# A change to a kernel

A Trainium2 kernel in raw Bass. Each change is traced through the code before it is run; then its result is given, and at the end why.

## The inputs

From the reference program:

~~~python
kernel_name = 'mk_seq_postln_d1_jaxref_r8_6734e9'
~~~

The reference program's inputs, by name, type and shape:

~~~text
L0_attn_x: float32 [8, 256, 128]
L0_attn_Wq: float32 [128, 128]
L0_attn_bq: float32 [128]
L0_attn_Wk: float32 [128, 8]
L0_attn_bk: float32 [8]
L0_attn_Wv: float32 [128, 8]
L0_attn_bv: float32 [8]
L0_attn_Wo: float32 [128, 128]
L0_attn_bo: float32 [128]
L0_ffn_g1: float32 [128]
L0_ffn_g2: float32 [128]
L0_ffn_wq: float32 [128, 1024]
L0_ffn_wk: float32 [128, 256]
L0_ffn_wv: float32 [128, 256]
L0_ffn_wo: float32 [1024, 128]
L0_ffn_router_w: float32 [128, 8]
L0_ffn_router_b: float32 [8]
L0_ffn_w1: float32 [8, 128, 256]
L0_ffn_w2: float32 [8, 128, 256]
L0_ffn_w3: float32 [8, 256, 128]
~~~

## The kernel

This version passes the check below. Parts that the changes do not touch are left out, as marked.

~~~python
from contextlib import ExitStack
import numpy as np
import concourse.bass as bass
from concourse import mybir
F32 = mybir.dt.float32
F32R = mybir.dt.float32r
BF16 = mybir.dt.bfloat16
ALU = mybir.AluOpType
ACT = mybir.ActivationFunctionType
AX = mybir.AxisListType
P = 128
NB, T, C = 8, 256, 128
NT = T // P
NTILES = NB * NT
H = 16
DA = C // H
DB = 64
HKV = 4
G = H // HKV
E, HID = 8, 256
CAP = NB * T // E
# ... lines 22 to 35 stand in the diff
BLOCKS = {DIAG0: (0, 0), OFF: (0, 1), DIAG1: (1, 1)}
CHUNKS = [(DIAG0, 0), (DIAG0, 1), (OFF, 0), (DIAG1, 0), (OFF, 1), (DIAG1, 1)]
KINDS_A = [DIAG0, OFF, DIAG1]
CHUNKS_A = [(kind, half) for kind in KINDS_A for half in range(2)]
NCH = len(CHUNKS)
ORDER = [("TA", "tv0"), ("TA", "tv1"), ("MA", "am0"), ("MA", "am1"), ("MB", "bm0"), ("MB", "bm1"),
# ... lines 42 to 48 left out
         ("PA", "qkv"), ("TB", "xfT"), ("SA", "av0"), ("PB", "r00"), ("PB", "r01"), ("PB", "r02"), ("TB", "lg"),
         ("PB", "r10"), ("PB", "r11"), ("PB", "r12"), ("SA", "av1"),
# ... lines 51 to 59 stand in the diff
    def __init__(self, banks):
        self.banks, self.at = banks, {}
        for step in range(FIRST, NB):
            for stage, name in ORDER:
# ... lines 64 to 79 stand in the diff
        return self.at[step, name] % self.banks
    def full(self, step, name):
# ... lines 82 to 84 left out
RING = Ring(4)
# ... lines 86 to 96 left out
    sb = np.concatenate([-np.sin(ang), np.sin(ang)], -1)
# ... lines 98 to 103 left out
    before = np.tile(np.tri(E, k=-1, dtype=np.float32).reshape(1, -1), (P, 1))
# ... lines 105 to 116 left out
CF_ID, CF_ROT, CF_IOTA, CF_DOWN, CF_ONES = 0, P, P + ROT, P + ROT + E, P + ROT + 2 * E
# ... lines 118 to 125 left out
E_A, E_B = len(CHUNKS_A), len(CHUNKS)
RG = P // 4
NROW = 3 * DA
# ... lines 129 to 132 left out
def build(nc, x, Wq, bq, Wk, bk, Wv, bv, Wo, bo, g1, g2, wq, wk, wv, wo, router_w, router_b,
          w1, w2, w3, cf, cb, out):
    with ExitStack() as ctx:
        inv_dram = nc.dram_tensor("inv_dram", (2 * H, P), F32, kind="Internal").ap()
        xs_dram = nc.dram_tensor("xs_dram", (ROWS + NB * T, C), F32, kind="Internal").ap()
        ys_dram = [nc.dram_tensor(f"ys_dram{i}", (P * n + 1, C), F32, kind="Internal").ap()
                   for i, n in enumerate(COUNT)]
        def rows(dram, lo, hi):
            return dram[P * lo:P * hi, :].rearrange("(t p) c -> p t c", p=P)
        def sb(name, shape, dt=F32):
            return ctx.enter_context(nc.sbuf_tensor(name, shape, dt))
        def psum(name, shape):
            return ctx.enter_context(nc.psum_tensor(name, shape, F32))
        def sem(name):
            return ctx.enter_context(nc.semaphore(name))
        ps_st = psum("ps_st", [P, 2, 2, 512])
        ps_r = psum("ps_r", [P, RING.banks, 512])
# ... lines 150 to 157 left out
        down = cft[:, CF_DOWN:CF_DOWN + E]
        spare = cft[:, CF_SPARE:CF_SPARE + NTILES]
        full_tiles = cft[:, CF_FULL:CF_FULL + 4]
        before = cft[:, CF_BEFORE:CF_BEFORE + E * E].rearrange("p (e f) -> p e f", e=E)
# ... lines 162 to 181 left out
        xf_all = x_all
# ... lines 183 to 194 left out
        pt = sb("pt", [P, 4, H, P])
# ... lines 196 to 210 left out
        vb = [sb(f"vb{u}", [P, NT, HKV, DB]) for u in range(2)]
        pvb = [sb(f"pvb{u}", [P, HKV // 2, NT, 512]) for u in range(2)]
        smb = sb("smb", [P, NT, 512])
# ... lines 214 to 226 left out
        ysb = flat_q[:, COUNT[0] * C:COUNT[0] * C + 4 * C].rearrange("p (a t c) -> p a t c", a=2, c=C)
# ... lines 228 to 234 left out
        oT = sb("oT", [P, HKV // 2, NT, G, P])
# ... lines 236 to 240 left out
        xf = sb("xf", [P, NT, C])
        xfT = sb("xfT", [P, T])
# ... lines 243 to 259 left out
        chosen = sb("chosen", [P, NTILES, E], BF16)
        over = late[:, 832:832 + 4 * E].rearrange("p (e j) -> p e j", e=E)
        pref = late[:, 864:864 + E * E].rearrange("p (e f) -> p e f", e=E)
        ended = late[:, 928:928 + COUNT[0] * E]
# ... lines 264 to 269 stand in the diff
        carrier = sb("carrier", [P, 1])
        map_in, share_in, keep_in = sem("map_in"), sem("share_in"), sem("keep_in")
        ch_in = sem("ch_in")
# ... lines 273 to 275 left out
        prod_e = sem("prod_e")
        hid_in = sem("hid_in")
# ... lines 278 to 284 stand in the diff
        wb_in = sem("wb_in")
        w12_in, w3_in = sem("w12_in"), sem("w3_in")
# ... lines 287 to 291 left out
        free = [sem(f"free{b}") for b in range(RING.banks)]
        sc_a, sc_b = sem("sc_a"), sem("sc_b")
        probs_a, probs_b = sem("probs_a"), sem("probs_b")
# ... lines 295 to 307 left out
        b_dma = sem("b_dma")
        inv_in = sem("inv_in")
        oT_in = sem("oT_in")
# ... lines 311 to 315 left out
        z_in = sem("z_in")
# ... lines 317 to 330 left out
        def emptied(eng, s, name):
            eng.wait_ge(free[RING.bank(s, name)], RING.freed(s, name) + 1)
# ... lines 333 to 337 left out
        def _(sp):
# ... lines 339 to 356 left out
            def divisors(s):
# ... lines 358 to 360 left out
                for b in range(2):
                    nc.sync.dma_start(oT[DB * b:DB * (b + 1)].rearrange("p k t g c -> p (k t g c)"),
                                      inv_dram[H * b:H * (b + 1), :].rearrange("(o h) c -> o (h c)", o=1)
                                      .broadcast_to([DB, H * P])) \
                        .then_inc(b_dma, 16)
            def row_of_max_a(s, t):
                emptied(sp, s, f"nm{t}")
                rows = qta[NROW::RG, :, P * t:P * (t + 1)]
                nc.sync.dma_start(rows.bitcast(F32), nega[t][:, :].bitcast(F32)).then_inc(r_dma[t], 16)
            for s in range(FIRST, NB):
                on = stages(s)
                if s + AHEAD["TA"] == NB:
                    sp.wait_ge(x1_in, NB)
# ... lines 374 to 391 left out
            sp.wait_ge(oT_in, 1 + NB - 1)
            nc.sync.dma_start(w3s, w3.rearrange("e (k p) c -> p e k c", p=P)).then_inc(w3_in, 16)
# ... lines 394 to 406 stand in the diff
                                  z_all[:, lo:hi, :]).then_inc(out_dma, 16)
            sp.wait_ge(out_dma, 16 * len(FINAL))
        @block.gpsimd
        def _(pool):
# ... lines 411 to 413 left out
            nc.gpsimd.memset(oT[:, 0, 0, 0, 0:1], 0.0).then_inc(oT_in, 1)
# ... lines 415 to 421 left out
            for u in range(2):
                ins = nc.gpsimd.memset(va[u][:, :, DA:DA + 1], 1.0)
            ins.then_inc(prep, 1)
            pool.wait_ge(c_in, C_IN)
            nc.gpsimd.tensor_copy(nrow[:, :, :].rearrange("p h (t c) -> p (h t) c", t=NT),
                                  kmask.unsqueeze(1).broadcast_to([P, H * NT, P])).then_inc(prep, 1)
# ... lines 428 to 440 left out
            def add_rotary(s, t):
                for i in range(3):
                    emptied(pool, s, f"p{t}{i}")
                    w = 512 if i < 2 else HKV * DB
                    part = qkr[:, t, 512 * i:512 * i + w]
                    nc.gpsimd.tensor_tensor(part, part, prod[:, (3 * t + i) % 2, 0:w], ALU.add).then_inc(add_in, 1)
            def scatter(i, lo, hi, src):
                pool.wait_ge(sc_in, i + 1)
                pool.wait_ge(z_dma, 48)
                for k in range(lo, hi):
                    nc.gpsimd.indirect_dma_start(xs_dram[:, :], bass.IndirectOffsetOnAxis(sidx[:, k:k + 1], 0),
                                                 src[:, k - lo, :], None).then_inc(sc_dma, 16)
            def keep_inputs(lo, hi, src):
                for k in range(lo, hi):
                    ins = nc.gpsimd.tensor_tensor(src[:, k - lo, :], src[:, k - lo, :],
                                                  wx[:, k:k + 1].broadcast_to([P, C]), ALU.mult)
                ins.then_inc(keep_in, 1)
            def gather(k, i, f):
                nc.gpsimd.indirect_dma_start(yg[i][:, k - PASSES[i][0], :], None, ys_dram[i][:, :],
# ... lines 460 to 466 stand in the diff
                            oT[:, k], pvb[1 - u][:, k, :, :].rearrange("p t (g c) -> p t g c", g=G), oT[:, k], ALU.mult)
                    ins.then_inc(oT_in, 1)
# ... lines 469 to 477 left out
                if "PB" in on:
                    pool.wait_ge(add_in, 6 * (s + 2) + 6)
                    if "SB" in on:
                        pool.wait_ge(full, RING.full(s, "sm1"))
# ... lines 482 to 486 left out
                if "TB" in on:
                    pool.wait_ge(xf_in, m + 1)
                    nc.gpsimd.tensor_copy(xf_all[:, NT * m:NT * (m + 1), :], xf[:, :, :]).then_inc(xfa_in, 1)
            lo, hi = PASSES[0]
            pool.wait_ge(sc_dma, 16 * (hi - lo))
            pool.wait_ge(share_in, 1)
# ... lines 493 to 515 stand in the diff
        def _(pe):
            order = iter(RING.at)
            def fill(s, name):
                assert next(order) == (s, name)
                b, f = RING.bank(s, name), RING.freed(s, name)
                if f > 0:
                    pe.wait_ge(free[b], f)
# ... lines 523 to 545 left out
            def scores_a(s, c):
                n = s + AHEAD["SA"]
                kind = KINDS_A[c]
                kt, qt = BLOCKS[kind]
# ... lines 550 to 557 left out
                for a in range(4):
                    rows = slice(RG * a, RG * a + NROW + 1)
# ... lines 560 to 632 left out
            def project_out(s):
                for t in range(NT):
                    o = fill(s, f"bo{t}")
                    if t == 0:
                        pe.wait_ge(oT_in, 1 + s)
# ... lines 638 to 655 left out
            def counts(part):
                lo, hi = PARTS[part]
                pe.wait_ge(oh_in, part + 1)
                fill(NB - (part == 0), f"cnt{part}")
                o = counted(part)
                nc.tensor.matmul(o, tri, oh_b[:, :, lo:hi, :], start=True, stop=False, skip_group_check=True)
                for i in range(hi - 1):
                    first = max(lo, i + 1)
                    mm = nc.tensor.matmul(o[:, :, first - lo:, :], cbt[:, CB_ONES:CB_ONES + P],
                                          oh_b[:, :, i, :].unsqueeze(2).broadcast_to([P, 2, hi - first, E]),
                                          start=False, stop=i == hi - 2, skip_group_check=True)
# ... lines 667 to 673 stand in the diff
                                 skip_group_check=True)
                for k in range(lo, hi):
                    mm = nc.tensor.matmul(o[:, k - lo + 1:, :], cbt[:, CB_ONES:CB_ONES + P],
                                          chosen[:, k, :].unsqueeze(1).broadcast_to([P, hi - k, E]),
                                          start=False, stop=k == hi - 1, skip_group_check=True)
                mm.then_inc(full, 1)
            def wide_weights(s, qt):
                for k in range(HKV // 2):
                    o = fill(s, f"ws{qt}{k}")
                    blocks = [DIAG0] if qt == 0 else [OFF, DIAG1]
                    for j, kind in enumerate(blocks):
                        for b in range(2):
# ... lines 686 to 690 left out
            def scores(s, pair):
# ... lines 692 to 696 left out
                for c, o in zip(chunks, banks):
                    kind, half = CHUNKS[c]
                    kt, qt = BLOCKS[kind]
                    if c < 2:
                        pe.wait_ge(probs_a, E_A * min(s + AHEAD["SA"] - 1, NB - 1) + (E_A - 1 + c))
                    if s or c > 1:
                        pe.wait_ge(probs_b, E_B * s + (c - 1))
# ... lines 704 to 707 left out
                for c, o in zip(chunks, banks):
                    kind, half = CHUNKS[c]
                    kt, qt = BLOCKS[kind]
                    kk, qq = slice(P * kt, P * (kt + 1)), slice(P * qt, P * (qt + 1))
                    for kl, ql in ((False, False), (True, False), (False, True)):
                        for b in range(2):
                            rows = slice(DB * b, DB * (b + 1))
# ... lines 715 to 735 left out
            def values(s, i):
                if "SB" not in stages(s):
                    return
                qt, pair = i // 2, i % 2
                o = fill(s, f"bv{i}")
                pe.wait_ge(probs_b, s * E_B + (1, 2, 4, NCH)[i])
                blocks = [(DIAG0, 0)] if qt == 0 else [(OFF, 0), (DIAG1, 1)]
                for j, (kind, kt) in enumerate(blocks):
                    for b in range(2):
                        hk = 2 * pair + b
                        mm = nc.tensor.matmul(o[DB * b:DB * (b + 1), :], vb[s % 2][:, kt, hk, :],
                                              pt_b(kind)[:, G * hk:G * (hk + 1), :], start=j == 0,
                                              stop=j == len(blocks) - 1, tile_position=(0, DB * b))
                mm.then_inc(full, 1)
            def weights(s, qt):
                if "SB" not in stages(s):
                    return
                if s == NB - 1:
                    wide_weights(s, qt)
                    return
                o = fill(s, f"sm{qt}")
                blocks = [DIAG0] if qt == 0 else [OFF, DIAG1]
                for j, kind in enumerate(blocks):
                    for hk in range(HKV):
                        mm = nc.tensor.matmul(o[RG * hk:RG * (hk + 1), :], ones_f[:, 0:RG],
                                              pt_b(kind)[:, G * hk:G * (hk + 1), :], start=j == 0,
                                              stop=j == len(blocks) - 1, tile_position=(0, RG * hk))
                mm.then_inc(full, 1)
# ... lines 764 to 778 left out
            def step(s):
# ... lines 780 to 801 left out
                if s == NB - 1:
                    counts(0)
                maxima_a(s, 2, 4)
                if "TA" in on:
                    project_out_a(s)
# ... lines 807 to 818 stand in the diff
                if "PB" in on:
                    pe.wait_ge(xn_in, s + AHEAD["PB"] + 1)
                    turn_x(s, "bx", xn)
                if "TB" in on:
                    project_out(s)
                maxima_a(s, 8, 10)
# ... lines 825 to 832 stand in the diff
                if "PB" in on:
# ... lines 834 to 863 left out
            def turn_slots(n, i, g):
                for k, (lo, hi) in enumerate(CHUNKS_X[i]):
                    if lo <= g[0] < hi:
                        pe.wait_ge(xe_in[i][k], 16)
                o = fill(NB, f"xg{n}")
                for t, tile in enumerate(g):
# ... lines 870 to 878 stand in the diff
                    expert.update(zip(tiles, at))
            def up(n, i, g):
                emptied(pe, NB, f"xg{n}")
                if n > 1:
                    pe.wait_ge(prod_e, n - 1)
                for t, tile in enumerate(g):
                    mm = nc.tensor.matmul(ps_st[:, n % 2, t, :], xgT[n % 2][:, P * t:P * (t + 1)],
                                          w12_flat[:, bass.ds(expert[tile] * 2, 2 * HID)], start=True, stop=True)
                mm.then_inc(up_full, 1)
            def turn_hidden(n, g):
                pe.wait_ge(hid_in, n + 1)
                o = fill(NB, f"ht{n}").rearrange("p (t k c) -> p t k c", t=2, k=HK)
                for t in range(len(g)):
                    for k in range(HK):
                        mm = nc.tensor.transpose(o[:, t, k, :], hid[:, n % 2, t, P * k:P * (k + 1)], ident)
                mm.then_inc(full, 1)
            def down(n, g):
                emptied(pe, NB, f"ht{n}")
                o = fill(NB, f"dn{n}")
                for t, tile in enumerate(g):
                    at = expert.pop(tile)
                    for k in range(HK):
# ... lines 901 to 910 stand in the diff
                        project_out(NB)
                    if name == "xfT":
                        turn_tokens(NB)
                    if name == "lg":
                        logits(NB)
# ... lines 916 to 942 stand in the diff
                nc.vector.tensor_tensor(root.a[:, :], root.r0[:, :], root.r0[:, :], ALU.mult).then_inc(chain, 1)
# ... lines 944 to 946 left out
                nc.vector.tensor_scalar(root.a[:, :], root.a[:, :], -0.5, 1.5, ALU.mult, ALU.add).then_inc(chain, 1)
# ... lines 948 to 950 left out
            def mean_square(src, root, chain, at, var):
                for t in range(NT):
                    nc.vector.tensor_tensor_reduce(junk[:, t, :], src[:, t, :], src[:, t, :], 1.0, 0.0, ALU.mult,
                                                   ALU.add, root.ss[:, t:t + 1]).then_inc(chain, 1)
# ... lines 955 to 958 left out
            def reduce_rows(s, name, lo, hi, heads_of):
                for i in range(lo, hi):
                    b = filled(dve, s, f"{name}{i}")
                    nc.vector.tensor_reduce(heads_of(i), ps_r[:, b, :].rearrange("p (h k) -> p h k", h=4 if i < 4 else 2),
                                            AX.X, ALU.max).then_inc(free[b], 1)
# ... lines 964 to 975 left out
            def rotate_a(s):
# ... lines 977 to 986 left out
                half = DA // 2
# ... lines 988 to 1025 left out
            def layernorm_a(s):
# ... lines 1027 to 1029 left out
                for t in range(NT):
                    ins = nc.vector.tensor_scalar(x1_all[:, NT * m + t, :], y_a[:, t, :], mv[:, t, 0:1],
# ... lines 1032 to 1034 left out
            def rotate(s, t):
                n = s + AHEAD["PB"]
                for i in range(3):
# ... lines 1038 to 1044 left out
                    half = DB // 2
# ... lines 1046 to 1057 left out
            def split(s, t):
                u, n = s % 2, s + AHEAD["PB"]
                for i in range(3):
# ... lines 1061 to 1064 left out
                    if i < 2:
                        ins = nc.vector.tensor_tensor(qlo[u][:, 4 * i:4 * i + 4, cols], src,
                                                      qhi[u][:, 4 * i:4 * i + 4, cols].bitcast(F32), ALU.subtract)
                    else:
                        for k in range(2):
                            half = slice(DB * k, DB * (k + 1))
                            ins = nc.vector.tensor_tensor(klo[u][half, :, cols], src[half, 0:2],
                                                          kdiag[u][half, :, k, cols].bitcast(F32), ALU.subtract)
                    ins.then_inc(free[b], 1)
            def invert(s):
                dve.wait_ge(s_dma, 32 * s)
                nc.vector.reciprocal(sums[:, :], sums[:, :]).then_inc(inv_sb, 1)
            def step(s):
# ... lines 1078 to 1087 left out
                if s == NB - 1:
                    first_choices(0)
                    admit(0)
# ... lines 1091 to 1097 stand in the diff
                maxima(s, 2, 4)
                if "TA" in on:
# ... lines 1100 to 1105 left out
                if "PB" in on:
                    dve.wait_ge(r0_p, n + 1)
                    newton(root_p, chain_p, CHAIN_B * n + 2)
                    for t in range(NT):
                        ins = nc.vector.scalar_tensor_tensor(xn[:, t, :], x1[:, t, :], root_p.r[:, t:t + 1],
                                                             g1b[:, :], ALU.mult, ALU.mult)
                    ins.then_inc(xn_in, 1)
# ... lines 1113 to 1121 left out
                if "TB" in on:
# ... lines 1123 to 1126 left out
                    for t in range(NT):
                        ins = nc.vector.scalar_tensor_tensor(xf[:, t, :], y[:, t, :], root_t.r[:, t:t + 1],
                                                             g2b[:, :], ALU.mult, ALU.mult)
                    ins.then_inc(xf_in, 1)
# ... lines 1131 to 1135 left out
                    rotate_a(s)
                if "PB" in on:
                    split(s, 0)
                if s == NB - 1:
                    divide_values(s, 0)
                if "TB" in on:
                    take_logits(s, m)
                if "PB" in on:
                    split(s, 1)
            at = [0]
            def link(ins):
                at[0] += 1
# ... lines 1148 to 1168 stand in the diff
                    link(ins)
                else:
                    ins.then_inc(oT_in, 1)
            def residual(s, m):
                for t in range(NT):
                    b = filled(dve, s, f"bo{t}")
                    TT(y[:, t, :], ps_r[:, b, 0:C], x1_all[:, NT * m + t, :], ALU.add).then_inc(free[b], 1)
                for t in range(NT):
                    emptied(dve, s, f"bo{t}")
                TT(z_all[:, NT * m:NT * (m + 1), :], x1_all[:, NT * m:NT * (m + 1), :], y[:, :, :], ALU.add) \
                    .then_inc(z_in, 1)
            def take_logits(s, m):
                b = filled(dve, s, "lg")
                V.tensor_copy(lg_all[:, NT * m:NT * (m + 1), :],
                              ps_r[:, b, 0:NT * E].rearrange("p (t e) -> p t e", t=NT)).then_inc(free[b], 1)
            def first_choices(part):
# ... lines 1185 to 1191 stand in the diff
                    link(TT(rt[:, 0, here], src, top[:, k, here].unsqueeze(2).broadcast_to([P, n, E]), ALU.is_equal))
                    link(TT(rt[:, 0, here], rt[:, 0, here], down.unsqueeze(1).broadcast_to([P, n, E]), ALU.mult))
                    link(V.tensor_reduce(ru[:, 0, here], rt[:, 0, here], AX.X, ALU.max))
                    link(TT(oh[:, k, here], rt[:, 0, here], ru[:, 0, here].unsqueeze(2).broadcast_to([P, n, E]),
# ... lines 1196 to 1201 left out
                TT(ru[:, 1, here], top[:, 1, here], top[:, 0, here], ALU.subtract).then_inc(oh_in, 1)
            def admit(part):
                lo, hi = PARTS[part]
                n = hi - lo
                here = slice(lo, hi)
                s = NB - (part == 0)
                b = filled(dve, s, f"cnt{part}")
                V.tensor_copy(rt[:, :, here], counted(part)).then_inc(free[b], 1)
                emptied(dve, s, f"cnt{part}")
                link(TT(rv[:, here], rt[:, 0, here], rt[:, 1, here], ALU.add))
                for k, seen in enumerate((rt[:, 0, here], rv[:, here])):
                    link(V.scalar_tensor_tensor(oh[:, k, here], seen, float(CAP), oh[:, k, here], ALU.is_lt, ALU.mult))
                for k in range(2):
                    link(TT(rt[:, k, here], oh[:, k, here], iota.unsqueeze(1).broadcast_to([P, n, E]), ALU.mult))
                link(TT(rv[:, here], rt[:, 0, here], rt[:, 1, here], ALU.max))
                link(V.tensor_reduce(slot[:, 0, here], rv[:, here], AX.X, ALU.max))
                TT(chosen[:, here], iota.unsqueeze(1).broadcast_to([P, n, E]),
                   slot[:, 0, here].unsqueeze(2).broadcast_to([P, n, E]), ALU.is_equal).then_inc(ch_in, 1)
            def shares(lo, hi, count):
                here = slice(lo, hi)
                dve.wait_ge(e_in, count)
# ... lines 1223 to 1227 left out
                link(TT(score[:, :, here], score[:, :, here], fits[:, :, here], ALU.subtract))
                link(TT(wy[:, here], fits[:, 0, here], fits[:, 1, here], ALU.add))
                TT(wx[:, here], score[:, 0, here], score[:, 1, here], ALU.add).then_inc(share_in, 1)
            def slots(i):
# ... lines 1232 to 1238 stand in the diff
                        full_tiles.unsqueeze(1).broadcast_to([P, E, 4]), ALU.is_gt))
                link(V.tensor_reduce(held, over[:, :, :], AX.X, ALU.add))
                link(TT(pref[:, :, :], held.unsqueeze(1).broadcast_to([P, E, E]), before, ALU.mult))
                link(V.tensor_reduce(first, pref[:, :, :], AX.X, ALU.add))
                link(V.tensor_scalar(last, first, float(P), float(P * START[i]), ALU.mult, ALU.add))
                TT(rt[:, 0, here], ranked(i)[:, 0:n, :], last.unsqueeze(1).broadcast_to([P, n, E]), ALU.add) \
                    .then_inc(free[b], 1)
# ... lines 1246 to 1256 left out
                V.tensor_scalar(tmap[:, START[i]:START[i] + count], ahead[:, 0:count], float(E - 1), float(HID),
                                ALU.min, ALU.mult).then_inc(map_in, 1)
# ... lines 1259 to 1263 left out
                step(s)
            def newton_root(v, a, r):
# ... lines 1266 to 1276 stand in the diff
                    dve.wait_ge(hid_in, n - 1)
                t = len(g)
                TT(gated[:, n % 2, 0:t, :], asb[:, n % 2, 0:t, :], ps_st[:, n % 2, 0:t, HID:], ALU.mult) \
                    .then_inc(prod_e, 1)
            def take_hidden(n, g):
                b = filled(dve, NB, f"ht{n}")
                w = len(g) * HID
                V.tensor_copy(hidT[:, n % 2].rearrange("p t k c -> p (t k c)")[:, 0:w], ps_r[:, b, 0:w]) \
                    .then_inc(free[b], 1)
            def take_outputs(n, g):
                b = filled(dve, NB, f"dn{n}")
                if n > 1:
# ... lines 1289 to 1310 stand in the diff
                for i in range(lo, hi):
                    ins = V.bn_aggr(fmv[:, i, :], fstat[:, i, :])
                link(ins)
                fv, fa, fr = (froot[:, x, lo:hi] for x in range(3))
                link(V.tensor_scalar(fv, fmv[:, lo:hi, 1], EPS_LN, None, ALU.add))
                newton_root(fv, fa, fr)
                for i in range(lo, hi):
# ... lines 1318 to 1330 stand in the diff
                    for t in range(NT):
# ... lines 1332 to 1365 stand in the diff
            nc.scalar.preload_act_table_set("natural_log_exp_and_others")
            act.wait_ge(w_in, W_IN)
# ... lines 1368 to 1374 left out
            def exp_a(s, c):
                n = s + AHEAD["SA"]
                kind, half = CHUNKS_A[c]
# ... lines 1378 to 1381 left out
            def exp(s, c):
                if "SB" in stages(s):
                    kind, half = CHUNKS[c]
                    act.wait_ge(sc_b, s * E_B + c + 1)
                    nc.scalar.activation(pt_b(kind)[:, 8 * half:8 * half + 8, :],
                                         ps_st[:, c % 2, :, :].rearrange("p b (h t) -> p (b h) t", h=4),
                                         ACT.Exp, scale=DB ** -0.5).then_inc(probs_b, 1)
            def neg_max(s):
# ... lines 1390 to 1392 left out
                nc.scalar.activation(negmax[:, :], ps_r[0:NT * H, b, 0:P], ACT.Copy, scale=-1.0) \
                    .then_inc(free[b], 1)
# ... lines 1395 to 1433 left out
            def high_parts(s, t):
                u = s % 2
                for i in range(3):
# ... lines 1437 to 1439 left out
                    if i < 2:
                        ins = nc.scalar.activation(qhi[u][:, 4 * i:4 * i + 4, cols], src, ACT.Copy)
# ... lines 1442 to 1446 left out
            def turned_tokens(s):
                b = filled(act, s, "xfT")
                nc.scalar.activation(xfT[:, :], ps_r[:, b, 0:T], ACT.Copy).then_inc(free[b], 1)
# ... lines 1450 to 1506 left out
            def weigh(lo, hi, count):
                act.wait_ge(oh_in, count)
                nc.scalar.activation(ru[:, 2, lo:hi], ru[:, 1, lo:hi], ACT.Exp).then_inc(e_in, 1)
            for s in range(FIRST, NB):
                step(s)
            def copy(n, g):
                act.wait_ge(up_full, n + 1)
                if n > 1:
                    act.wait_ge(prod_e, n - 1)
                t = len(g)
                nc.scalar.activation(asb[:, n % 2, 0:t, :], ps_st[:, n % 2, 0:t, 0:HID], ACT.Copy).then_inc(a_in, 1)
            def take_slots(n, g):
                b = filled(act, NB, f"xg{n}")
                w = len(g) * P
                nc.scalar.activation(xgT[n % 2][:, 0:w], ps_r[:, b, 0:w], ACT.Copy).then_inc(free[b], 1)
            def gelu(n, g):
                act.wait_ge(prod_e, n + 1)
                if n > 1:
                    filled(act, NB, f"ht{n - 2}")
# ... lines 1526 to 1546 stand in the diff
def kernel(**inputs):
    import concourse.bacc as bacc
# ... lines 1549 to 1560 left out
~~~

## The check

Each version is built for the chip and then run in the instruction-level simulator with its race detector on. The run must end, and the outputs must be finite and agree with the reference within bounds. A version can fail by a data race, a semaphore race, a deadlock, NaN or inf, wrong values, a read of memory that it has not written, or a refusal by the build. The simulator fills memory that was never written with NaN and refuses most reads of bytes that still belong to an earlier tile. The race detector takes semaphore waits and drains, with what follows from them, as order. Queue order serves between TensorE's matmuls and transposes, except in the row-tile case below; on another engine it does not order a compute instruction's write after an earlier compute instruction's read, whatever the distance. It also counts as data races, when nothing orders them, two engines on one PSUM bank and 32-partition quadrant, reads included; two matmuls from different row tiles of one tiling mode into one bank and quadrant; and two Pool instructions in which different Q7 cores both read or both write the same 16 partitions, the cores being counted from each operand's start partition. A wait on an engine's compute instruction covers its earlier compute instructions. Most reads of SBUF or PSUM bytes last written under another tensor's name are refused, padding included.

## Change 1, to the kernel above

~~~diff
--- before.py
+++ after.py
@@ -22,14 +22,17 @@
 EPS_LN, EPS_RMS = 1e-5, 1e-6
 NEG = -1e30
 PASSES = [(0, NTILES - 2 * NT), (NTILES - 2 * NT, NTILES)]
-PARTS = [PASSES[0], (NTILES - 2 * NT, NTILES - NT), (NTILES - NT, NTILES)]
+PARTS = PASSES
 COUNT = [hi - lo + E - 1 for lo, hi in PASSES]
 START = [0, COUNT[0]]
 ROWS = P * 4 * E
 assert P * sum(COUNT) < ROWS
-GROUPS = [[list(range(START[i] + k, START[i] + min(k + 2, COUNT[i]))) for k in range(0, COUNT[i], 2)] for i in range(2)]
+GROUPS = [(i, list(range(START[i] + k, START[i] + min(k + 2, COUNT[i])))) for i in range(2) for k in range(0, COUNT[i], 2)]
+NG = len(GROUPS)
+NG0 = (COUNT[0] + 1) // 2
 CHUNKS_X = [[(START[i] + k, START[i] + min(k + 4, COUNT[i])) for k in range(0, COUNT[i], 4)] for i in range(2)]
-FINAL = [(0, 6), (6, 12), (12, 16)]
+GATHERS = [(0, 6), (6, 12), (12, 16)]
+FINAL = PASSES
 QA = DA * (H + 1)
 QB = (H + HKV) * DB
 DIAG0, OFF, DIAG1 = 0, 1, 2
@@ -51,9 +54,8 @@
          ("PA", "qT0"), ("PA", "qT1"), ("PA", "kT0"), ("PA", "kT1")]
 AHEAD = {"PA": 4, "MA": 3, "SA": 3, "TA": 2, "PB": 2, "MB": 1, "SB": 0, "TB": -1}
 FIRST = -AHEAD["PA"]
-AT_LAST = {"bv0": ["bv0", "cnt0"], "bv2": ["bv2", "rk0"], "sm0": ["ws00", "ws01"], "sm1": ["ws10", "ws11"]}
-BETWEEN = {(0, 0, 0): ["cnt1"], (0, 0, 1): ["bo0", "bo1"], (0, 2, 1): ["xfT"], (0, 3, 0): ["lg"], (0, 4, 0): ["cnt2"],
-           (0, 5, 0): ["rk1"]}
+AT_LAST = {"bv0": ["bv0", "cnt0"], "sm0": ["ws00", "ws01", "rk0"], "bv3": [], "sm1": ["ws10", "ws11", "bv3"]}
+BETWEEN = {(0, 1): ["bo0", "bo1"], (2, 1): ["xfT"], (3, 0): ["lg"], (4, 0): ["cnt1"], (5, 0): ["rk1"]}
 def stages(step):
     return {x for x, a in AHEAD.items() if 0 <= step + a < NB}
 class Ring:
@@ -64,16 +66,12 @@
                 if stage in stages(step):
                     for n in AT_LAST.get(name, [name]) if step == NB - 1 else [name]:
                         self.add(step, n)
-        n = 0
-        for i, groups in enumerate(GROUPS):
-            self.add(NB, f"xg{n}")
-            for k in range(len(groups)):
-                for name in BETWEEN.get((i, k, 0), []) + [f"ht{n - 1}"] * (k > 0) \
-                        + [f"xg{n + 1}"] * (k + 1 < len(groups)) + [f"dn{n - 2}"] * (k > 1) + BETWEEN.get((i, k, 1), []):
-                    self.add(NB, name)
-                n += 1
-            for name in (f"ht{n - 1}", f"dn{n - 2}", f"dn{n - 1}"):
+        self.add(NB, "xg0")
+        for n in range(NG + 1):
+            for name in BETWEEN.get((n, 0), []) + [f"ht{n - 1}"] * (n > 0) + [f"xg{n + 1}"] * (n + 1 < NG) \
+                    + [f"dn{n - 2}"] * (n > 1) + BETWEEN.get((n, 1), []):
                 self.add(NB, name)
+        self.add(NB, f"dn{NG - 1}")
     def add(self, step, name):
         self.at[step, name] = len(self.at)
     def bank(self, step, name):
@@ -264,6 +262,7 @@
         held, first, last = (late[:, 1096 + E * i:1096 + E * (i + 1)] for i in range(3))
         ahead = late[:, 1120:1120 + COUNT[0]]
         fits, score = (late[:, at:at + 2 * NTILES].rearrange("p (k t) -> p k t", k=2) for at in (736, 1220))
+        inv_t = sb("inv_t", [P, 512 // RG])
         wy, wx = (late[:, at:at + NTILES] for at in (768, 784))
         fmv = late[:, 1140:1140 + 2 * NTILES].rearrange("p (t k) -> p t k", k=2)
         froot = late[:, 1172:1172 + 3 * NTILES].rearrange("p (k t) -> p k t", k=3)
@@ -278,7 +277,7 @@
         zx_in, z_dma, sc_in, sc_dma = sem("zx_in"), sem("z_dma"), sem("sc_in"), sem("sc_dma")
         xe_in = [[sem(f"xe_in{i}{k}") for k in range(len(CHUNKS_X[i]))] for i in range(2)]
         ys_dma = [sem("ys_dma0"), sem("ys_dma1")]
-        yg_in = [sem(f"yg_in{i}") for i in range(len(FINAL))]
+        yg_in = [sem(f"yg_in{i}") for i in range(len(GATHERS))]
         chain_f, fin_in = sem("chain_f"), sem("fin_in")
         inv_sb = sem("inv_sb")
         w_in, c_in = sem("w_in"), sem("c_in")
@@ -394,13 +393,10 @@
             sp.wait_ge(sc_dma, 16 * (PASSES[0][1] - PASSES[0][0]))
             for k, (lo, hi) in enumerate(CHUNKS_X[0]):
                 nc.sync.dma_start(xe[0][:, lo:hi, :], rows(xs_dram, lo, hi)).then_inc(xe_in[0][k], 16)
-            n = 0
-            for i, groups in enumerate(GROUPS):
-                for g in groups:
-                    emptied(sp, NB, f"dn{n}")
-                    nc.sync.dma_start(rows(ys_dram[i], g[0] - START[i], g[-1] + 1 - START[i]), ysb[:, n % 2, 0:len(g), :]) \
-                        .then_inc(ys_dma[n % 2], 16)
-                    n += 1
+            for n, (i, g) in enumerate(GROUPS):
+                emptied(sp, NB, f"dn{n}")
+                nc.sync.dma_start(rows(ys_dram[i], g[0] - START[i], g[-1] + 1 - START[i]), ysb[:, n % 2, 0:len(g), :]) \
+                    .then_inc(ys_dma[n % 2], 16)
             for i, (lo, hi) in enumerate(FINAL):
                 sp.wait_ge(fin_in, i + 1)
                 nc.sync.dma_start(out.rearrange("b (t p) c -> p (b t) c", p=P)[:, lo:hi, :],
@@ -460,7 +456,7 @@
                                              bass.IndirectOffsetOnAxis(gidx[:, k:k + 1], 0)).then_inc(yg_in[f], 16)
             for s in range(FIRST, NB):
                 on, u, m = stages(s), s % 2, s - 1
-                if "TB" in on and s < NB - 1:
+                if "TB" in on:
                     pool.wait_ge(b_dma, 32 * s)
                     for k in range(HKV // 2):
                         ins = nc.gpsimd.tensor_tensor(
@@ -493,23 +489,21 @@
             keep_inputs(lo, hi, xf_all)
             pool.wait_ge(xfa_in, NB - 1)
             pool.wait_ge(xf_in, NB)
-            scatter(1, *PARTS[1], xf_all[:, PARTS[1][0]:, :])
-            scatter(1, *PARTS[2], xf)
+            scatter(1, NTILES - 2 * NT, NTILES - NT, xf_all[:, NTILES - 2 * NT:, :])
+            scatter(1, NTILES - NT, NTILES, xf)
             pool.wait_ge(sc_dma, 16 * NTILES)
             for k, (lo, hi) in enumerate(CHUNKS_X[1]):
                 nc.gpsimd.dma_start(xe[1][:, lo - START[1]:hi - START[1], :], rows(xs_dram, lo, hi)) \
                     .then_inc(xe_in[1][k], 16)
             pool.wait_ge(share_in, 2)
-            keep_inputs(*PARTS[1], xf_all[:, PARTS[1][0]:, :])
-            keep_inputs(*PARTS[2], xf)
-            n = len(GROUPS[0])
+            keep_inputs(NTILES - 2 * NT, NTILES - NT, xf_all[:, NTILES - 2 * NT:, :])
+            keep_inputs(NTILES - NT, NTILES, xf)
             for a in range(2):
-                pool.wait_ge(ys_dma[a], 16 * ((n + 1 - a) // 2))
+                pool.wait_ge(ys_dma[a], 16 * ((NG0 + 1 - a) // 2))
             for k in range(*PASSES[0]):
                 gather(k, 0, k // 6)
-            n += len(GROUPS[1])
             for a in range(2):
-                pool.wait_ge(ys_dma[a], 16 * ((n + 1 - a) // 2))
+                pool.wait_ge(ys_dma[a], 16 * ((NG + 1 - a) // 2))
             for k in range(*PASSES[1]):
                 gather(k, 1, 2)
         @block.tensor
@@ -667,7 +661,7 @@
                 mm.then_inc(full, 1)
             def ranks(i):
                 lo, hi = PASSES[i]
-                pe.wait_ge(ch_in, (1, 3)[i])
+                pe.wait_ge(ch_in, i + 1)
                 fill(NB - 1 + i, f"rk{i}")
                 o = ranked(i)
                 nc.tensor.matmul(o[:, 0:hi - lo, :], tri, chosen[:, lo:hi, :], start=True, stop=False,
@@ -807,12 +801,12 @@
                 maxima(s, 2, 4)
                 values(s, 1)
                 weights(s, 0)
+                if s == NB - 1:
+                    ranks(0)
                 scores(s, 1)
                 maxima_a(s, 4, 6)
                 maxima(s, 4, 6)
                 values(s, 2)
-                if s == NB - 1:
-                    ranks(0)
                 maxima_a(s, 6, 8)
                 max_rows_a(s, 0)
                 scores(s, 2)
@@ -825,8 +819,12 @@
                 maxima(s, 6, 8)
                 if "PB" in on:
                     project(s, 0)
-                values(s, 3)
-                weights(s, 1)
+                if s == NB - 1:
+                    weights(s, 1)
+                    values(s, 3)
+                else:
+                    values(s, 3)
+                    weights(s, 1)
                 maxima_a(s, 10, 12)
                 max_rows_a(s, 1)
                 maxima(s, 8, 10)
@@ -870,9 +868,10 @@
                     mm = nc.tensor.transpose(o[:, P * t:P * (t + 1)], xe[i][:, tile - START[i], :], ident)
                 mm.then_inc(full, 1)
             expert = {}
-            def find_experts(i, k):
-                tiles = [tile for g in GROUPS[i][k:k + 2] for tile in g]
+            def find_experts(n):
+                tiles = [tile for _, g in GROUPS[n:n + 2] for tile in g]
                 if tiles:
+                    pe.wait_ge(map_in, GROUPS[min(n + 1, NG - 1)][0] + 1)
                     _, at = nc.values_load_multi_w_load_instructions(
                         tmap[0:1, tiles[0]:tiles[-1] + 1], engines=[mybir.EngineType.PE],
                         min_val=0, max_val=(E - 1) * HID)
@@ -901,10 +900,10 @@
                         mm = nc.tensor.matmul(o[:, C * t:C * (t + 1)], hidT[:, n % 2, t, k, :],
                                               w3_flat[:, bass.ds(at + C * k, C)], start=k == 0, stop=k == HK - 1)
                 mm.then_inc(full, 1)
-            def between(i, k, half):
-                for name in BETWEEN.get((i, k, half), []):
-                    if name in ("cnt1", "cnt2"):
-                        counts(int(name[3:]))
+            def between(n, half):
+                for name in BETWEEN.get((n, half), []):
+                    if name == "cnt1":
+                        counts(1)
                     if name == "rk1":
                         ranks(1)
                     if name == "bo0":
@@ -916,27 +915,23 @@
             pe.wait_ge(w12_in, 32)
             pe.wait_ge(w3_in, 16)
             pe.wait_ge(probs_b, NB * E_B)
-            n = 0
-            for i, groups in enumerate(GROUPS):
-                pe.wait_ge(map_in, i + 1)
-                turn_slots(n, i, groups[0])
-                find_experts(i, 0)
-                for k, g in enumerate(groups):
-                    up(n, i, g)
-                    if k % 2:
-                        find_experts(i, k + 1)
-                    between(i, k, 0)
-                    if k > 0:
-                        turn_hidden(n - 1, groups[k - 1])
-                    if k + 1 < len(groups):
-                        turn_slots(n + 1, i, groups[k + 1])
-                    if k > 1:
-                        down(n - 2, groups[k - 2])
-                    between(i, k, 1)
-                    n += 1
-                turn_hidden(n - 1, groups[-1])
-                down(n - 2, groups[-2])
-                down(n - 1, groups[-1])
+            turn_slots(0, *GROUPS[0])
+            find_experts(0)
+            for n, (i, g) in enumerate(GROUPS):
+                up(n, i, g)
+                if n % 2:
+                    find_experts(n + 1)
+                between(n, 0)
+                if n > 0:
+                    turn_hidden(n - 1, GROUPS[n - 1][1])
+                if n + 1 < NG:
+                    turn_slots(n + 1, *GROUPS[n + 1])
+                if n > 1:
+                    down(n - 2, GROUPS[n - 2][1])
+                between(n, 1)
+            turn_hidden(NG - 1, GROUPS[NG - 1][1])
+            down(NG - 2, GROUPS[NG - 2][1])
+            down(NG - 1, GROUPS[NG - 1][1])
         @block.vector
         def _(dve):
             def newton(root, chain, at):
@@ -1091,7 +1086,6 @@
                     invert_weights(s, 0)
                     slots(0)
                     shares(*PASSES[0], 1)
-                    scale_values(s, 1 - s % 2)
                 maxima_a(s, 2, 4)
                 if "TA" in on:
                     residual_a(s)
@@ -1148,21 +1142,20 @@
                 ins.then_inc(chain_r, 1)
                 dve.wait_ge(chain_r, at[0])
             TT, V = nc.vector.tensor_tensor, nc.vector
-            def scale_values(s, u):
-                dve.wait_ge(b_dma, 32 * s)
-                for k in range(HKV // 2):
-                    ins = TT(oT[:, k], pvb[u][:, k, :, :].rearrange("p t (g c) -> p t g c", g=G), oT[:, k], ALU.mult)
-                ins.then_inc(oT_in, 1)
             def invert_weights(s, t):
+                turned = vb[0][:, :, :, :].rearrange("p t k d -> p (t k d)")
                 for k in range(HKV // 2):
                     b = filled(dve, s, f"ws{t}{k}")
-                    V.reciprocal(smb[:, k, :], ps_r[:, b, :]).then_inc(free[b], 1)
+                    V.transpose(turned, ps_r[:, b, :]).then_inc(free[b], 1)
+                    emptied(dve, s, f"ws{t}{k}")
+                    link(V.reciprocal(inv_t[:, :], turned.rearrange("p (j r) -> p j r", r=RG)[:, :, 0]))
+                    link(V.transpose(smb[:, k, :].rearrange("p (j r) -> p j r", r=RG),
+                                     inv_t[:, :].unsqueeze(2).broadcast_to([P, 512 // RG, RG])))
             def divide_values(s, t):
                 if t == 0:
                     filled(dve, s, "bo1")
                 emptied(dve, s, ("bv1", "bv3")[t])
                 for k in range(HKV // 2):
-                    emptied(dve, s, f"ws{t}{k}")
                     ins = TT(oT[:, k, t], pvb[s % 2][:, k, t, :].rearrange("p (g c) -> p g c", g=G),
                              smb[:, k, :].rearrange("p (g c) -> p g c", g=G), ALU.mult)
                 if t == 0:
@@ -1185,7 +1178,7 @@
                 lo, hi = PARTS[part]
                 n = hi - lo
                 here = slice(lo, hi)
-                emptied(dve, NB - 2 + part, "lg")
+                emptied(dve, NB - 2 + 2 * part, "lg")
                 src = lg_all[:, here, :]
                 for k in range(2):
                     link(V.tensor_reduce(top[:, k, here], src, AX.X, ALU.max))
@@ -1232,7 +1225,7 @@
                 lo, hi = PASSES[i]
                 n, count = hi - lo, COUNT[i]
                 here = slice(lo, hi)
-                dve.wait_ge(ch_in, (1, 3)[i])
+                dve.wait_ge(ch_in, i + 1)
                 b = filled(dve, NB - 1 + i, f"rk{i}")
                 total = ranked(i)[:, n, :]
                 link(TT(over[:, :, :], total.unsqueeze(2).broadcast_to([P, E, 4]),
@@ -1266,11 +1259,11 @@
                 I32 = mybir.dt.int32
                 link(V.tensor_scalar(a.bitcast(I32), v.bitcast(I32), 1, None, ALU.logical_shift_right))
                 link(V.tensor_scalar(r.bitcast(I32), a.bitcast(I32), -1, 0x5f3759df, ALU.mult, ALU.add))
+                link(V.tensor_scalar(v, v, -0.5, None, ALU.mult))
                 for _ in range(3):
                     link(TT(a, r, r, ALU.mult))
                     link(TT(a, a, v, ALU.mult))
-                    link(V.tensor_scalar(a, a, -0.5, 1.5, ALU.mult, ALU.add))
-                    link(TT(r, r, a, ALU.mult))
+                    link(V.scalar_tensor_tensor(r, a, 1.5, r, ALU.add, ALU.mult))
             def gate(n, g):
                 dve.wait_ge(a_in, n + 1)
                 if n > 1:
@@ -1289,22 +1282,22 @@
                     dve.wait_ge(ys_dma[n % 2], 16 * (n // 2))
                 V.tensor_copy(ysb[:, n % 2, 0:len(g), :], ps_r[:, b, 0:len(g) * C].rearrange("p (t c) -> p t c", c=C)) \
                     .then_inc(free[b], 1)
-            def combine(f):
-                lo, hi = FINAL[f]
-                i = f // 2
-                dve.wait_ge(keep_in, (1, 3)[i])
-                dve.wait_ge(yg_in[f], 16 * (hi - lo))
+            def add_kept(lo, hi, count):
+                dve.wait_ge(keep_in, count)
                 for k in range(lo, hi):
-                    kept = xf[:, k - PARTS[2][0], :] if k >= PARTS[2][0] else xf_all[:, k, :]
+                    kept = xf[:, k - (NTILES - NT), :] if k >= NTILES - NT else xf_all[:, k, :]
                     ins = TT(z_all[:, k, :], z_all[:, k, :], kept, ALU.add)
                 link(ins)
+            def add_outputs(part):
+                lo, hi = GATHERS[part]
+                i = part // 2
+                dve.wait_ge(yg_in[part], 16 * (hi - lo))
                 for k in range(lo, hi):
                     ins = V.scalar_tensor_tensor(z_all[:, k, :], yg[i][:, k - PASSES[i][0], :], wy[:, k:k + 1],
                                                  z_all[:, k, :], ALU.mult, ALU.add)
                 link(ins)
             def layernorm(f):
                 lo, hi = FINAL[f]
-                combine(f)
                 for i in range(lo, hi):
                     ins = V.bn_stats(fstat[:, i, :], z_all[:, i, :])
                 link(ins)
@@ -1318,13 +1311,11 @@
                     ins = V.tensor_scalar(z_all[:, i, :], z_all[:, i, :], fmv[:, i, 0:1], froot[:, 2, i:i + 1],
                                           ALU.subtract, ALU.mult)
                 ins.then_inc(fin_in, 1)
-            def between(i, k, half):
-                if (i, k, half) == (0, 0, 0):
-                    admit(1)
-                if (i, k, half) == (0, 0, 1):
+            def between(n, half):
+                if (n, half) == (0, 1):
                     residual(NB, NB - 1)
                     mean_square(y, root_t, chain_t, CHAIN_B * (NB - 1), var_t)
-                if (i, k, half) == (0, 1, 0):
+                if (n, half) == (1, 0):
                     dve.wait_ge(var_t, NB)
                     newton_root(root_t.v[:, :], root_t.a[:, :], root_t.r[:, :])
                     dve.wait_ge(xfa_in, NB - 1)
@@ -1332,34 +1323,41 @@
                         ins = V.scalar_tensor_tensor(xf[:, t, :], y[:, t, :], root_t.r[:, t:t + 1], g2b[:, :],
                                                      ALU.mult, ALU.mult)
                     ins.then_inc(xf_in, 1)
-                if (i, k, half) == (0, 3, 0):
+                if (n, half) == (3, 0):
                     take_logits(NB, NB - 1)
-                    first_choices(2)
-                if (i, k, half) == (0, 4, 0):
-                    admit(2)
-                if (i, k, half) == (0, 5, 0):
+                    first_choices(1)
+                if (n, half) == (4, 0):
+                    admit(1)
+                if (n, half) == (5, 0):
                     slots(1)
-                if (i, k, half) == (0, 8, 1):
+                if (n, half) == (8, 1):
                     shares(*PASSES[1], 2)
+                if (n, half) == (12, 1):
+                    dve.wait_ge(z_in, NB)
+                    add_kept(0, 6, 1)
+                if (n, half) == (13, 1):
+                    add_kept(6, 12, 1)
+                if (n, half) == (14, 1):
+                    add_kept(12, 16, 3)
+                if (n, half) == (15, 1):
+                    add_outputs(0)
             invert_weights(NB - 1, 1)
             divide_values(NB - 1, 1)
-            first_choices(1)
-            n = 0
-            for i, groups in enumerate(GROUPS):
-                for k, g in enumerate(groups):
-                    gate(n, g)
-                    between(i, k, 0)
-                    if k > 0:
-                        take_hidden(n - 1, groups[k - 1])
-                    if k > 1:
-                        take_outputs(n - 2, groups[k - 2])
-                    between(i, k, 1)
-                    n += 1
-                take_hidden(n - 1, groups[-1])
-                take_outputs(n - 2, groups[-2])
-                take_outputs(n - 1, groups[-1])
-            for f in range(len(FINAL)):
-                layernorm(f)
+            for n, (i, g) in enumerate(GROUPS):
+                gate(n, g)
+                between(n, 0)
+                if n > 0:
+                    take_hidden(n - 1, GROUPS[n - 1][1])
+                if n > 1:
+                    take_outputs(n - 2, GROUPS[n - 2][1])
+                between(n, 1)
+            take_hidden(NG - 1, GROUPS[NG - 1][1])
+            take_outputs(NG - 2, GROUPS[NG - 2][1])
+            take_outputs(NG - 1, GROUPS[NG - 1][1])
+            add_outputs(1)
+            layernorm(0)
+            add_outputs(2)
+            layernorm(1)
         @block.scalar
         def _(act):
             nc.scalar.dma_start(x_all[:, 0:NT, :], x[0].rearrange("(t p) c -> p t c", p=P)).then_inc(x0_in, 16)
@@ -1526,21 +1524,18 @@
                 t = len(g)
                 nc.scalar.activation(hid[:, n % 2, 0:t, :], gated[:, n % 2, 0:t, :], ACT.Gelu).then_inc(hid_in, 1)
             nc.scalar.preload_act_table_set("gelu_and_others")
-            n = 0
-            for i, groups in enumerate(GROUPS):
-                take_slots(n, groups[0])
-                for k, g in enumerate(groups):
-                    copy(n, g)
-                    if k + 1 < len(groups):
-                        take_slots(n + 1, groups[k + 1])
-                    gelu(n, g)
-                    if (i, k) == (0, 2):
-                        turned_tokens(NB)
-                    if (i, k) == (0, 7):
-                        nc.scalar.preload_act_table_set("natural_log_exp_and_others")
-                        weigh(*PASSES[1], 3)
-                        nc.scalar.preload_act_table_set("gelu_and_others")
-                    n += 1
+            take_slots(0, GROUPS[0][1])
+            for n, (i, g) in enumerate(GROUPS):
+                copy(n, g)
+                if n + 1 < NG:
+                    take_slots(n + 1, GROUPS[n + 1][1])
+                gelu(n, g)
+                if n == 2:
+                    turned_tokens(NB)
+                if n == 7:
+                    nc.scalar.preload_act_table_set("natural_log_exp_and_others")
+                    weigh(*PASSES[1], 2)
+                    nc.scalar.preload_act_table_set("gelu_and_others")
 _NAMES = ["L0_attn_x", "L0_attn_Wq", "L0_attn_bq", "L0_attn_Wk", "L0_attn_bk", "L0_attn_Wv", "L0_attn_bv",
           "L0_attn_Wo", "L0_attn_bo", "L0_ffn_g1", "L0_ffn_g2", "L0_ffn_wq", "L0_ffn_wk", "L0_ffn_wv",
           "L0_ffn_wo", "L0_ffn_router_w", "L0_ffn_router_b", "L0_ffn_w1", "L0_ffn_w2", "L0_ffn_w3"]
~~~

### Trace

1. Hunks, in the diff's order.
   - Constants: PARTS becomes the two PASSES, GROUPS is flattened to (pass, tiles), and NG, NG0, GATHERS and the two-part FINAL are added.
   - AT_LAST and BETWEEN: `rk0` moves behind `ws01`, `bv3` moves behind `ws11`, and the between names are rekeyed.
   - Ring: the tail over NB is one pipeline without a drain between passes.
   - SBUF: `inv_t` [P, 16] F32 is added. Semaphores: `yg_in` is sized by GATHERS.
   - SP: the output loop over flat groups.
   - Pool: the oT scaling now also runs at s = 7; scatter, keep and gather counts are rewritten.
   - PE: ch_in waits, `ranks(0)` moved, `weights(7,1)` before `values(7,3)`, find_experts with its map_in wait, flat group loop.
   - DVE: `scale_values` removed, `invert_weights` through two transposes and `vb[0]`, `emptied` dropped in divide_values, lg wait index, ch_in wait, shorter Newton, split combine, flat loop.
   - ACT: flat loop, weigh count 2.

2. Sizes. PASSES = [(0,12),(12,16)], so COUNT = [19, 11] and START = [0, 19]. Pass 0 has 10 groups, pass 1 has 6, NG = 16, NG0 = 10. The old counts from `len(groups)` were also 10 and 16. For NG0 the ys_dma waits are 16*5 and 16*5, matching groups 0 to 9 alternating. For NG they are 16*8 each. These close.

3. oT at step 7. Does removing `scale_values` lose an increment? stages(7) has TB because 7 - 1 = 6. Pool now executes `if "TB" in on:` at s = 7, reads `pvb[1 - u]` = pvb[0] as the removed `scale_values(s, 1 - s % 2)` did, and ends in `ins.then_inc(oT_in, 1)`. With the memset's 1 plus s = 1..7 the count is 8, which meets `pe.wait_ge(oT_in, 1 + s)` at s = 7 and SP's `1 + NB - 1`. DVE overwrites oT only after `filled(dve, s, "bo1")`, behind the project_out reads. Closed.

4. The transposed reciprocal. RG = 32. Row copies of the sum are identical across a head's 64 rows. After the first 32x32 block transpose, `turned[p, 32j + r]` is sum 32j + p%32 for every r; r = 0 is taken, so `inv_t[p, j]` holds its reciprocal. The broadcast operand transposed back gives `smb[p, 32j + r]` = 1/sum(32j + r). The values are right. `turned` is vb[0], 2*4*64 = 512 floats. Does PE still read it? Step 7 uses `vb[s % 2]` = vb[1]; the reads of vb[0] in step 6 precede the ws00 fill on PE, and `filled` waits for that. `emptied` orders turned before the reciprocal, and link orders the rest. The Trainium skill, on its VectorE page, gives the 32x32 block form and does not state whether a step-0 source is legal, so a small build risk stays.

5. Newton. v becomes -0.5v; a = r*r*v; `scalar_tensor_tensor(r, a, 1.5, r, ALU.add, ALU.mult)` gives (a + 1.5)*r. Same iteration, and each op is linked. Closed.

6. Ring order at the last step. Active stages at s = 7: PA 11, MA 10, SA 10, TA 9, PB 9 and MB 8 are out of range; only SB and TB remain. PE's printed step gives values 1, weights 0 (ws00, ws01), rk0, values 2, then `project_out(s)` (bo0, bo1), which stands before the `maxima(s, 6, 8)` hunk, then ws10, ws11, bv3. ORDER's printed line 49 follows the omitted lines 42-48, which hold bv3 and sm1; it has PA `qkv`, inactive, then TB `xfT`, then SA and PB names that are inactive, then TB `lg`. The sequence is therefore:
   ws00, ws01, rk0, bv2, bo0, bo1, ws10, ws11, bv3, xfT, lg.
   Old sequence: ..., bv2, rk0, bo0, bo1, bv3, ws10, ws11, xfT, lg.

7. Four banks, `self.at[step, name] % self.banks`, so each name reuses the bank of the name four earlier. In the new order: bo0 on ws00, bo1 on ws01, ws10 on rk0, ws11 on bv2, bv3 on bo0, xfT on bo1, lg on ws10. In the old order: xfT on bo1, lg on bv3. Question: can ws10 be released before lg is filled?

8. PE fills lg under `if f > 0: pe.wait_ge(free[b], f)`, so it waits for the release of every earlier tenant of that bank, ws10 the last of them. ws10 is released only by `V.transpose(turned, ps_r[:, b, :]).then_inc(free[b], 1)` in `invert_weights(NB - 1, 1)`. That call is printed after the DVE step loop. DVE's step(7) itself contains `if "TB" in on: take_logits(s, m)`, which starts with `b = filled(dve, s, "lg")`. So DVE waits in step 7 for lg to be full, PE waits for ws10 to be freed before it fills lg, and DVE frees ws10 only after step 7 ends.

9. Could the hidden names of ORDER break the distance of four? ws10, ws11, bv3 come from one AT_LAST entry, so they are contiguous. An additional active name between sm1 and xfT would shift lg. But in the old order one such name X gives ws10, ws11, X, xfT, lg, with lg on ws10, and two give lg on ws11. Both would have hung the passing kernel by the same cycle. Three would put xfT on ws10; its reader is ACT, yet PE would still stall before lg. Longer runs would stall at one of the extra names. So no such name stands there.

   Could another increment satisfy the count? `free[b]` gets one increment per tenant; bv3 and ws11 sit in other banks. Could step 7's lg be absent? `first_choices(1)` formerly waited on `NB - 2 + part` = 7, so it exists.

10. Does the old code escape? Its lg waited for bv3, a bank whose release does not depend on the post-loop `invert_weights`: since the old version passed and `take_logits` sits in step 7, that release came earlier. The movement of bv3 behind ws11 is exactly what turned the dependency onto ws10.

11. Remaining places. ranks(0): PE waits ch_in 1, from admit(0), which DVE issues before `invert_weights(s, 0)`; slots(0) then reads rk0. No cycle. find_experts waits map_in 2 when n + 1 reaches group 10, in trip n = 9 with find_experts(10); slots(1) is in DVE trip 5. Closed. `weigh(*PASSES[1], 2)` matches two oh_in increments, and first_choices(1) is in DVE trip 3 before ACT's trip 7. GATHERS 0, 1 take 6 gathers each and 2 takes 4. Both FINAL parts match fin_in 1 and 2.

12. Weighing. The arithmetic and token counts close, and the step-0 transpose operand is only a possible refusal. The cycle of step 8 is certain on every schedule: PE at the fill of (7, lg) against DVE at take_logits in step 7. No printed access ahead of it races. The forecast is a deadlock in step 7.

Verdict before the run: it deadlocks (chance of passing: 4 in 100).

### Result

The version failed with a data race.

~~~text
RaceCondition: Single-core race (core 0)
READ(pt) without proper synchronization with prior op WRITE(pt) which is Activation instruction #369, but this READ is only synchronized with Activation instructions through #368.
Prior Instruction I-7362 : ACT Activation wait:S[sc_b]>=47 out=[dt.float32@pt_set+3072:[[8192, 128], [1, 1024]]] in=[dt.float32@ps_st_set:[[2048, 128], [1, 1024]], 0, 0.125, 0] func=ActivationFunctionType.Exp  update:S[probs_b]++1
Current Instruction I-3444 :  PE Matmult wait:S[free0]>=127 out=[dt.float32@ps_r_set:[[2048, 64], [1, 512]]] in=[dt.float32@pt_set+3072:[[8192, 128], [1, 512]], dt.float32@cft_set+432:[[674, 128], [1, 64]]] start_tensor_calc=True stop_tensor_calc=False tile_size=(128, 64) tile_position=(0, 0) 
~~~

## Trying a fix

The ACT line is the Exp of step 7, chunk 4, (OFF, 1): sc_b>=47 is 7*6 + 5, and pt+3072 is kind 1, head 8. Its increment makes probs_b 47. The PE line is the first ws11 matmul, heads 8 to 11; free0>=127 is its fill. values(7, 2) waited only for 42 + 4 = 46. The 48 stood in values(7, 3), which the change put behind weights(7, 1). ws11 also reads chunk 5, so 48 must precede the weights. The same swap hides the deadlock of step 8: ws11 has index 508, ws10 507, lg 511, both in bank 3. ws10 must therefore be freed before take_logits; inverting there keeps the new order, while restoring bv3 would undo it.

~~~diff
--- before.py
+++ after.py
@@ -821,4 +821,5 @@
                     project(s, 0)
                 if s == NB - 1:
+                    pe.wait_ge(probs_b, NB * E_B)
                     weights(s, 1)
                     values(s, 3)
@@ -1133,4 +1134,5 @@
                 if s == NB - 1:
                     divide_values(s, 0)
+                    invert_weights(s, 1)
                 if "TB" in on:
                     take_logits(s, m)
@@ -1342,5 +1344,4 @@
                 if (n, half) == (15, 1):
                     add_outputs(0)
-            invert_weights(NB - 1, 1)
             divide_values(NB - 1, 1)
             for n, (i, g) in enumerate(GROUPS):
~~~

The wait for 48 covers chunks 4 and 5, whose scores PE issued earlier. DVE now frees ws10 and ws11 before take_logits; PE fills both before lg, so the earlier waits add no cycle. The first half of divide_values is linked, so smb may be overwritten, and nothing printed rewrites it before the second half. The main risk is a left-out alias or a later fault in the merged expert pipeline, which has not yet run. Chance of passing: 77 in 100.

The patched version passed the check.

The run confirms that the two repairs together suffice for the check; neither was tested alone, so the deadlock was never seen, and the patched version was not run on a chip. The wait cures the race. It stands before both fills, so ws10, which needs only 46, also waits for 48: a wait placed at `k == 1` of `wide_weights(s, 1)` would keep that overlap. Inverting earlier keeps the change's PE order.

## Why change 1 failed

The rule that decides the case is in the message: a read needs synchronization with the prior write. A semaphore wait is such order, and it also serves the instructions behind it on the same engine. `wide_weights` shows no `probs_b` wait of its own in its printed lines. Before the change it stood behind the wait for `NCH` in `values(s, 3)` and inherited it.

The second fault has its own rule: an engine must not wait for a fill when that fill needs the release of an earlier tenant of the bank that the same engine issues only later in its own program. Before the change lg followed bv3 in its bank, so the release of ws10 after the DVE loop came in time.

The Trainium skill's architecture overview says that engines run in parallel and synchronize only through semaphores, so a chip could read stale or partial probabilities.

The trace in hindsight. The order in step 6, "ws10, ws11, bv3", is right, but steps 6 and 7 checked the swap for PSUM banks only. No step asked whether the operands of ws11 were ready. Reading the `probs_b` waits of `values` against `CHUNKS` would have shown 46 held and 48 needed. Step 12's "No printed access ahead of it races" is therefore false.

The cycle of steps 7 and 8 holds: lg shares ws10's bank, while `take_logits` precedes the release of ws10. That no further name stands between ws11 and lg is not read from the left-out lines of ORDER and of PE's step; it rests on step 9's argument from the pass of the old version, and so does the index 511 of lg in the try. It was not run, because the race on ws11 comes before PE fills lg. The patched version lacks that cycle.

Step 9 also miscounts: in the old order two extra names, not three, would put xfT on ws10's bank; three would put the third extra name there.

To carry over. When two producers or consumers on one engine are swapped, list for each moved block the semaphore waits it inherited from the block formerly ahead of it, and compare that count with the last chunk it reads, besides checking the ring banks.
